# A change to a kernel

A Trainium2 kernel in raw Bass. Each change is traced through the code before it is run; then its result is given, and at the end why.

## The inputs

From the reference program:

~~~python
kernel_name = 'mk_seq_postln_d1_jaxref_r4_d93ed7'
~~~

The reference program's inputs, by name, type and shape:

~~~text
L0_attn_x: float32 [2, 2048, 256]
L0_attn_w_dw: float32 [256, 3]
L0_attn_w_pw: float32 [256, 256]
L0_attn_w_qkv: float32 [768, 256]
L0_attn_w_o: float32 [256, 256]
L0_attn_w_gate: float32 [256, 256]
L0_attn_b_gate: float32 [256]
L0_attn_ln_g: float32 [256]
L0_attn_ln_b: float32 [256]
L0_attn_w_moe_gate: float32 [4, 256]
L0_attn_w1: float32 [4, 1024, 256]
L0_attn_b1: float32 [4, 1024]
L0_attn_w2: float32 [4, 256, 1024]
L0_attn_b2: float32 [4, 256]
L0_ffn_W_router: float32 [256, 8]
L0_ffn_b_router: float32 [8]
L0_ffn_W1: float32 [8, 256, 1024]
L0_ffn_b1: float32 [8, 1024]
L0_ffn_W2: float32 [8, 1024, 256]
L0_ffn_b2: float32 [8, 256]
~~~

## The kernel

This version passes the check below. Parts that the changes do not touch are left out, as marked.

~~~python
from contextlib import ExitStack
import numpy as np
import concourse.bass as bass
from concourse import mybir
ALU = mybir.AluOpType
ACT = mybir.ActivationFunctionType
AX = mybir.AxisListType
F32 = mybir.dt.float32
F16 = mybir.dt.float16
U32 = mybir.dt.uint32
I32 = mybir.dt.int32
P = 128
B, T, D = 2, 2048, 256
NTOK = B * T
KD = D // P
CH = P
NCH = NTOK // CH
BLK = 512
CPB = BLK // CH
# ... lines 20 to 25 stand in the diff
E2 = 8
W1C, W2C = KD * FF, FC * D
WC = W1C + W2C
TILE = 256
CAP = NTOK + 2 * TILE
LEAST = 2 * NTOK // TILE
MOST = LEAST + E2
SCALE = 256.0
INV = 1.0 / SCALE
NR = 8
NG = NCH // NR
EPS = 1e-5
# ... lines 38 to 49 stand in the diff
         "cnt", "idx", "pos"]
R_ACT = ["xhi"]
R_PE = ["xt", "rl", "rk"]
R_POOL = ["veps", "rstd", "keepx", "sent"]
def build(nc, x, xT, small, wdw, rows, moe1, moe1_b, moe2, moe2_b, b2rows, rope, masks, out):
    nc.disable_value_cache = True
    with ExitStack() as ctx:
        def sb(name, shape, dt=F32):
            return ctx.enter_context(nc.sbuf_tensor(name, shape, dt))
# ... lines 59 to 65 left out
        small_hi, small_lo = sb("small_hi", [P, SMALL], F16), sb("small_lo", [P, SMALL], F16)
        w_hi, w_lo = sb("w_hi", [P, E1, WC], F16), sb("w_lo", [P, E1, WC], F16)
# ... lines 68 to 76 left out
        b2_row = sb("b2_row", [P, (E1 + E2) * D], F16)
        rope_s = sb("rope_s", [P, T // CH, 2, DH])
        masks_s = sb("masks_s", [P, masks.shape[1]])
        MO = {}
        o = 0
        for name, n in (("ident", P), ("causal", P), ("block", H // 2 * HE), ("even", 1), ("odd", 1),
                        ("keep", NCH + 1), ("new", NCH + 1), ("iota8", E2), ("base", E2)):
# ... lines 84 to 89 stand in the diff
        px5 = sb("px5", [P, D])
        zeros = px5
        xall = sb("xall", [P, NCH, D])
        xTb = sb("xTb", [P, 2, KD, BLK + 2])
        yT = sb("yT", [P, KD, CH])
        y_hi, y_lo = sb("y_hi", [P, KD, CH], F16), sb("y_lo", [P, KD, CH], F16)
        x2T = sb("x2T", [P, KD, CH + 1])
        x2_hi, x2_lo = sb("x2_hi", [P, KD, CH], F16), sb("x2_lo", [P, KD, CH], F16)
        dT, d_hi, d_lo = yT, y_hi, y_lo
        vext = sb("vext", [P, H, HE])
        x2tok = sb("x2tok", [P, D])
        gz, gt = sb("gz", [P, D]), sb("gt", [P, D])
# ... lines 102 to 110 stand in the diff
        a_hi, a_lo = sb("a_hi", [P, KD, CH], F16), sb("a_lo", [P, KD, CH], F16)
        g2, x3 = gz, sb("x3", [P, D])
        bn, mv, rstd = sb("bn", [P, 6]), sb("mv", [P, 2]), sb("rstd", [P, 1])
        h0 = sb("h0", [P, D])
        hT_hi, hT_lo = sb("hT_hi", [P, 2, KD, BLK], F16), sb("hT_lo", [P, 2, KD, BLK], F16)
        gm, gn, ge, gs, gr = sb("gm", [P, 1]), sb("gn", [P, 1]), sb("ge", [P, E1]), sb("gs", [P, 1]), sb("gr", [P, 1])
        gw = sb("gw", [P, 2, CPB, E1])
        acc = sb("acc", [P, 2, CPB, D])
        s32 = sb("s32", [P, 2, BLK])
        h_hi, h_lo = sb("h_hi", [P, 4, BLK], F16), sb("h_lo", [P, 4, BLK], F16)
        pbn, pmv, prstd = sb("pbn", [P, 6]), sb("pmv", [P, 2]), sb("prstd", [P, 1])
        px_hi, px_lo = sb("px_hi", [P, KD, CH], F16), sb("px_lo", [P, KD, CH], F16)
# ... lines 123 to 125 left out
        m1, m2, m12 = sb("m1", [P, E2]), sb("m2", [P, E2]), sb("m12", [P, E2], F16)
# ... lines 127 to 151 left out
        A = [ps(f"A{i}") for i in range(4)]
# ... lines 153 to 163 left out
        cst = sem("cst")
        b2_act, b2_dve = sem("b2_act"), sem("b2_dve")
        fdve, fact, fpe = sem("fdve"), sem("fact"), sem("fpe")
        tdve, tact, tpe, tpool = sem("tdve"), sem("tact"), sem("tpe"), sem("tpool")
# ... lines 168 to 180 left out
        def at(steps, q, name):
            if steps in (R_DVE, R_ACT, R_PE, R_POOL):
                q = q + 1
            return q * len(steps) + (steps.index(name) + 1)
        def before_chunk(eng, q, *waits, wait=None):
            for s, steps, name in waits:
                if not (isinstance(q, int) and q == 0):
                    wait(s, at(steps, q - 1, name)) if wait else eng.wait_ge(s, at(steps, q - 1, name))
# ... lines 189 to 194 left out
        def _(sp):
# ... lines 196 to 202 left out
            def load_xT(n):
                nb = n if n < NBLK else 0
# ... lines 205 to 236 left out
            sp.dma_start(yg[bass.ds(ng * TILE, E2 * TILE), :].rearrange("(s p) d -> p s d", p=P),
                         zeros[:, :].unsqueeze(1).broadcast_to([P, E2 * TILE // P, D])).then_inc(tail_done, 16)
# ... lines 239 to 260 left out
        def _(pe):
# ... lines 262 to 264 left out
            mm = nc.tensor.matmul
            def three(outp, wl, xl, first=True, last=True):
                n = len(wl[0])
                for k in range(n):
                    for i, (a, b) in enumerate(((0, 0), (0, 1), (1, 0))):
                        ins = mm(outp, wl[a][k], xl[b][k], start=first and k == 0 and i == 0,
                                 stop=last and k == n - 1 and i == 2, skip_group_check=True)
                return ins
            def ks(t, off=0, n=None):
                return [t[:, k, off:off + n] if n else t[:, k, :] for k in range(KD)]
            def front_pw(q):
                pe.wait_ge(fact, at(F_ACT, q, "yhi"))
                pe.wait_ge(fdve, at(F_DVE, q, "ylo"))
                before_chunk(pe, q, (tdve, T_DVE, "kvt"))
                for eh in range(KD):
                    ins = three(A[1][:, eh * P:(eh + 1) * P],
                                [ks(cols(small_hi, PW, D), eh * P, P), ks(cols(small_lo, PW, D), eh * P, P)],
                                [ks(y_hi), ks(y_lo)])
                ins.then_inc(fpe, 1)
            def front_qkv(q):
                pe.wait_ge(fact, at(F_ACT, q, "dhi"))
                pe.wait_ge(fdve, at(F_DVE, q, "dlo"))
                before_chunk(pe, q, (tact, T_ACT, "ahi"), (tdve, T_DVE, "alo"))
# ... lines 288 to 291 left out
                three(A[2][:, D:2 * D], [ks(d_hi), ks(d_lo)],
                      [ks(cols(small_hi, WG, D)), ks(cols(small_lo, WG, D))]).then_inc(fpe, 1)
                before_chunk(pe, q, (tdve, T_DVE, "attn"))
                if not (isinstance(q, int) and q <= 8):
                    pe.wait_ge(rdve, at(R_DVE, q - 9, "cnt"))
                for k in range(KD):
# ... lines 298 to 316 stand in the diff
                for half in range(KD):
                    o = half * H // 2 * HE
# ... lines 319 to 325 stand in the diff
                    ins = mm(A[1][:, half * H // 2 * HE:(half + 1) * H // 2 * HE], phi[:, D + half * P:D + (half + 1) * P],
                             vext[:, half * H // 2:(half + 1) * H // 2, :], start=True, stop=True, skip_group_check=True)
                ins.then_inc(tpe, 1)
            def at_(q):
                pe.wait_ge(tdve, at(T_DVE, q, "attn"))
                for k in range(KD):
                    ins = nc.tensor.transpose(A[2][:, k * P:(k + 1) * P], attn[:, k * P:(k + 1) * P], ident)
                ins.then_inc(tpe, 1)
            def wo(q):
                pe.wait_ge(tact, at(T_ACT, q, "ahi"))
                pe.wait_ge(tdve, at(T_DVE, q, "alo"))
                three(A[3][:, 0:D], [ks(a_hi), ks(a_lo)],
                      [ks(cols(small_hi, WO, D)), ks(cols(small_lo, WO, D))]).then_inc(tpe, 1)
            def ht(q):
                pe.wait_ge(tpool, at(T_POOL, q, "hb"))
                for k in range(KD):
                    ins = nc.tensor.transpose(A[3][:, D + k * P:D + (k + 1) * P], h0[:, k * P:(k + 1) * P], ident)
                ins.then_inc(tpe, 1)
            def lg(q, b, j):
                pe.wait_ge(tact, at(T_ACT, q, "hhi"))
                pe.wait_ge(tdve, at(T_DVE, q, "hlo"))
                s = b % 2
                three(A[3][:, 0:E1], [[t[:, s, k, j * P:(j + 1) * P] for k in range(KD)] for t in (hT_hi, hT_lo)],
                      [ks(cols(small_hi, MG, E1)), ks(cols(small_lo, MG, E1))]).then_inc(tpe, 1)
            def g1(b, n, i):
                e, c, s = n // FC, n % FC, b % 2
                u = i * E1 * FC + n
                if n == 0:
                    pe.wait_ge(tact, at(T_ACT, i * CPB + CPB - 1, "hhi"))
                    pe.wait_ge(tdve, at(T_DVE, i * CPB + CPB - 1, "hlo"))
# ... lines 356 to 361 left out
            def g2_(n, i):
# ... lines 363 to 366 left out
                if c == 0:
# ... lines 368 to 370 left out
                    for t in range(CPB):
                        mm(Yb[t // 2][:, (t % 2) * D:(t % 2 + 1) * D], ones[:, :], b2_row[:, e * D:(e + 1) * D],
                           start=t % 2 == 0, stop=False, skip_group_check=True)
                for t in range(CPB):
                    w = [t2[:, e, W1C + c * D:W1C + (c + 1) * D] for t2 in (w_hi, w_lo)]
                    ins = three(Yb[t // 2][:, (t % 2) * D:(t % 2 + 1) * D],
                                [[h_hi[:, s, t * P:(t + 1) * P]], [h_lo[:, s, t * P:(t + 1) * P]]],
                                [[w[0]], [w[1]]], first=False, last=c == FC - 1)
                ins.then_inc(g2_done, 1)
            def post_xt(p):
                pe.wait_ge(rdve, at(R_DVE, p, "x5"))
                before_chunk(pe, p, (rdve, R_DVE, "cnt"))
                for k in range(KD):
                    ins = nc.tensor.transpose(A[0][:, k * P:(k + 1) * P], px5[:, k * P:(k + 1) * P], ident)
                ins.then_inc(rpe, 1)
# ... lines 386 to 390 left out
            def post_rk(p):
                pe.wait_ge(rdve, at(R_DVE, p, "m12"))
                mm(A[0][:, 2 * D - 2 * E2:2 * D - E2], before[:, :], m12[:, :], start=True, stop=True, skip_group_check=True)
                mm(A[0][:, 2 * D - E2:2 * D], ones[:, :], m12[:, :], start=True, stop=True, skip_group_check=True)\
                    .then_inc(rpe, 1)
            def step(b, i, j, ffn=True, att=True, post=True):
# ... lines 397 to 403 stand in the diff
                        if c == 4: wo(q)
                    if post:
                        p = (i - 1) * CPB + j
                        if c == 4: post_xt(p)
                        if c == 5: post_rl(p)
                        if c == 6: post_rk(p)
                    if att:
                        if c == 6: ht(q); front_qkv(q + 1)
# ... lines 412 to 424 stand in the diff
            for j in range(CPB):
                step(-1, -1, j, ffn=False, post=False)
            for j in range(CPB):
                step(0, 0, j, post=False)
            with pe.Fori(0, (NBLK - 2) // 2) as i:
                for b in (1, 2):
                    for j in range(CPB):
                        step(b, 2 * i + b, j)
            pe.wait_ge(fact, at(F_ACT, NCH, "gt"))
            for j in range(CPB):
                step(NBLK - 1, NBLK - 1, j, att=False)
            for n in (2, 1):
                g2_(E1 * FC - n, NBLK - 1)
            for j in range(CPB):
                step(NBLK, NBLK, j, ffn=False, att=False)
            def transposes(g):
# ... lines 441 to 443 left out
                for s in range(2):
                    for k in range(KD):
                        ins = nc.tensor.transpose(A[0][:, k * TILE + s * P:k * TILE + (s + 1) * P],
                                                  xin[:, s, k * P:(k + 1) * P], ident)
                ins.then_inc(xt_done, 1)
            transposes(0)
            with pe.Fori(0, E2 // 2) as ep:
                for s in range(2):
# ... lines 452 to 456 left out
                    with pe.Fori(0, nt) as t:
# ... lines 458 to 460 left out
                        for n in range(FC + 4):
# ... lines 462 to 469 left out
                            if n >= 4:
# ... lines 471 to 479 left out
                                for r in range(2):
                                    ins = three(Yb[0][:, r * D:(r + 1) * D],
# ... lines 482 to 485 left out
        def _(dve):
# ... lines 487 to 490 left out
            def split_lo(out_, in_, hi, scale=1.0):
                return V.scalar_tensor_tensor(out=out_, in0=in_, scalar=scale, in1=hi, op0=ALU.mult, op1=ALU.subtract)
            def front_conv(q, b, j, i):
                xt = xTb[:, b % 2]
                if j == 0:
                    dve.wait_ge(l_xT, 16 * (i + 1))
                before_chunk(dve, q, (fact, F_ACT, "dhi"), (fdve, F_DVE, "dlo"))
                for tap in range(3):
                    for k in range(KD):
                        src, w = xt[:, k, j * CH + tap:j * CH + tap + CH], wdw_s[:, k * 3 + tap:k * 3 + tap + 1]
                        if tap == 0:
                            V.tensor_scalar(yT[:, k, :], src, w, None, ALU.mult).then_inc(fdve, 1)
                        else:
                            dve.wait_ge(fdve, at(F_DVE, q, f"conv{tap - 1}{'ab'[k]}"))
                            V.scalar_tensor_tensor(out=yT[:, k, :], in0=src, scalar=w, in1=yT[:, k, :],
                                                   op0=ALU.mult, op1=ALU.add).then_inc(fdve, 1)
                dve.wait_ge(fact, at(F_ACT, q, "yhi"))
                dve.wait_ge(fdve, at(F_DVE, q, "conv2b"))
                before_chunk(dve, q, (fpe, F_PE, "gate"))
                split_lo(y_lo[:, :, :], yT[:, :, :], y_hi[:, :, :]).then_inc(fdve, 1)
            def front_x2(q, b, j):
                xt = xTb[:, b % 2]
                before_chunk(dve, q, (fpe, F_PE, "x2t"), (fact, F_ACT, "x2hi"), (fdve, F_DVE, "delta"))
                if isinstance(q, int) and q == 0:
                    V.memset(x2T[:, :, 0:1], 0.0).then_inc(fdve, 1)
                else:
                    V.tensor_scalar(x2T[:, :, 0:1], x2T[:, :, CH:CH + 1], MO["keep"][:, bass.ds(q, 1)], None,
                                    ALU.mult).then_inc(fdve, 1)
                dve.wait_ge(fpe, at(F_PE, q, "pw"))
                dve.wait_ge(fdve, at(F_DVE, q, "halo"))
                V.scalar_tensor_tensor(out=x2T[:, :, 1:CH + 1], in0=A[1][:, 0:D].rearrange("p (k n) -> p k n", k=KD),
                                       scalar=INV, in1=xt[:, :, 2 + j * CH:2 + j * CH + CH],
                                       op0=ALU.mult, op1=ALU.add).then_inc(fdve, 1)
                dve.wait_ge(fdve, at(F_DVE, q, "x2"))
                V.scalar_tensor_tensor(out=x2T[:, :, 0:1], in0=x2T[:, :, 1:2], scalar=MO["new"][:, bass.ds(q, 1)],
                                       in1=x2T[:, :, 0:1], op0=ALU.mult, op1=ALU.add).then_inc(fdve, 1)
                dve.wait_ge(fdve, at(F_DVE, q, "first"))
                V.tensor_tensor(dT[:, :, :], x2T[:, :, 1:CH + 1], x2T[:, :, 0:CH], ALU.subtract).then_inc(fdve, 1)
                dve.wait_ge(fact, at(F_ACT, q, "x2hi"))
                before_chunk(dve, q, (fpe, F_PE, "v"))
                split_lo(x2_lo[:, :, :], x2T[:, :, 1:CH + 1], x2_hi[:, :, :]).then_inc(fdve, 1)
                dve.wait_ge(fact, at(F_ACT, q, "dhi"))
                dve.wait_ge(fdve, at(F_DVE, q, "delta"))
                split_lo(d_lo[:, :, :], dT[:, :, :], d_hi[:, :, :]).then_inc(fdve, 1)
            def front_phi(q, c):
                cos = rope_s[:, bass.ds(c, 1), 0, :].broadcast_to([P, 2 * H, DH])
                sin = rope_s[:, bass.ds(c, 1), 1, :].broadcast_to([P, 2 * H, DH])
                qk = A[1][:, :].rearrange("p (h d) -> p h d", d=DH)
                dve.wait_ge(fpe, at(F_PE, q, "qk"))
                before_chunk(dve, q, (fdve, F_DVE, "phi"), (tpe, T_PE, "at"))
                V.tensor_tensor(r1[:, :].rearrange("p (h d) -> p h d", d=DH), qk, cos, ALU.mult).then_inc(fdve, 1)
                r2v = r2[:, :].rearrange("p (h d) -> p h d", d=DH)
                V.tensor_tensor(r2v[:, :, 0:DH:2], qk[:, :, 1:DH:2], sin[:, :, 0:DH:2], ALU.mult).then_inc(fdve, 1)
                V.tensor_tensor(r2v[:, :, 1:DH:2], qk[:, :, 0:DH:2], sin[:, :, 1:DH:2], ALU.mult).then_inc(fdve, 1)
                dve.wait_ge(fdve, at(F_DVE, q, "rot_sin_b"))
                V.tensor_tensor(rq[:, :], r1[:, :], r2[:, :], ALU.add).then_inc(fdve, 1)
                dve.wait_ge(fdve, at(F_DVE, q, "rot"))
                V.tensor_scalar(phm[:, :], rq[:, :], 0.0, None, ALU.min).then_inc(fdve, 1)
            def front_phi2(q):
                dve.wait_ge(fact, at(F_ACT, q, "vext"))
                before_chunk(dve, q, (fact, F_ACT, "gt"), (tdve, T_DVE, "x3"))
                V.scalar_tensor_tensor(out=gz[:, :], in0=A[2][:, D:2 * D], scalar=INV, in1=rows_s[:, 0:D],
                                       op0=ALU.mult, op1=ALU.add).then_inc(fdve, 1)
                dve.wait_ge(fact, at(F_ACT, q, "phiexp"))
# ... lines 555 to 565 stand in the diff
            def tail_mask(q):
                dve.wait_ge(tpe, at(T_PE, q, "score"))
                before_chunk(dve, q, (tpe, T_PE, "av"))
                for j in range(4):
                    V.tensor_tensor(sm[:, j, :, :], A[j][:, :].rearrange("p (m n) -> p m n", m=4),
                                    causal.unsqueeze(1).broadcast_to([P, 4, CH]), ALU.mult).then_inc(tdve, 1)
            def tail_attn(q):
                o = A[0][:, 0:H * HE].rearrange("p (h e) -> p h e", e=HE)
                dve.wait_ge(tpe, at(T_PE, q, "av"))
                before_chunk(dve, q, (tdve, T_DVE, "attn"), (tpe, T_PE, "at"))
                V.tensor_scalar(den[:, :].unsqueeze(2), o[:, :, DH:HE], 1e-6, None, ALU.add).then_inc(tdve, 1)
                dve.wait_ge(tdve, at(T_DVE, q, "den"))
                V.reciprocal(rden[:, :], den[:, :]).then_inc(tdve, 1)
                dve.wait_ge(tdve, at(T_DVE, q, "rden"))
                V.tensor_tensor(attn[:, :].rearrange("p (h d) -> p h d", d=DH), o[:, :, 0:DH],
                                rden[:, :].unsqueeze(2).broadcast_to([P, H, DH]), ALU.mult).then_inc(tdve, 1)
                dve.wait_ge(tpe, at(T_PE, q, "kv"))
                V.tensor_tensor(kvt[:, :, :], A[1][:, 0:H * HE].rearrange("p (k n) -> p k n", k=KD),
                                MO["block"].unsqueeze(1).broadcast_to([P, KD, H // 2 * HE]), ALU.mult).then_inc(tdve, 1)
                dve.wait_ge(tdve, at(T_DVE, q, "kvt"))
                V.tensor_tensor(state[:, :, :], state[:, :, :], kvt[:, :, :], ALU.add).then_inc(tdve, 1)
            def tail_alo(q):
                dve.wait_ge(tact, at(T_ACT, q, "ahi"))
                before_chunk(dve, q, (tpe, T_PE, "wo"))
                split_lo(a_lo[:, :, :], A[2][:, 0:D].rearrange("p (k n) -> p k n", k=KD), a_hi[:, :, :]).then_inc(tdve, 1)
            def norm(sem_, steps, q, bn_, mv_, src, names):
                V.bn_stats(bn_[:, :], src).then_inc(sem_, 1)
# ... lines 593 to 595 left out
            def tail_x3(q):
                dve.wait_ge(tpe, at(T_PE, q, "wo"))
                dve.wait_ge(fact, at(F_ACT, q, "gt"))
                V.scalar_tensor_tensor(out=g2[:, :], in0=gt[:, :], scalar=1.0, in1=A[3][:, 0:D],
                                       op0=ALU.add, op1=ALU.mult).then_inc(tdve, 1)
                dve.wait_ge(tdve, at(T_DVE, q, "g2"))
                dve.wait_ge(fact, at(F_ACT, q, "x2tok"))
                before_chunk(dve, q, (tpool, T_POOL, "rstd"))
                V.scalar_tensor_tensor(out=x3[:, :], in0=g2[:, :], scalar=0.5 * INV, in1=x2tok[:, :],
                                       op0=ALU.mult, op1=ALU.add).then_inc(tdve, 1)
                dve.wait_ge(tdve, at(T_DVE, q, "x3"))
                norm(tdve, T_DVE, q, bn, mv, x3[:, :], ("bn",))
            def tail_h0(q):
                dve.wait_ge(tpool, at(T_POOL, q, "rstd"))
                dve.wait_ge(tdve, at(T_DVE, q, "aggr"))
                before_chunk(dve, q, (tpe, T_PE, "ht"))
                V.tensor_scalar(h0[:, :], x3[:, :], mv[:, 0:1], rstd[:, 0:1], ALU.subtract, ALU.mult).then_inc(tdve, 1)
            def tail_hlo(q, b, j):
                dve.wait_ge(tact, at(T_ACT, q, "hhi"))
                split_lo(hT_lo[:, b % 2, :, j * CH:(j + 1) * CH], A[3][:, D:2 * D].rearrange("p (k n) -> p k n", k=KD),
                         hT_hi[:, b % 2, :, j * CH:(j + 1) * CH]).then_inc(tdve, 1)
            def tail_gmax(q):
                dve.wait_ge(tpe, at(T_PE, q, "lg"))
                before_chunk(dve, q, (tdve, T_DVE, "gw"), (tact, T_ACT, "gexp"))
                V.tensor_reduce(gm[:, :], A[3][:, 0:E1], AX.X, ALU.max).then_inc(tdve, 1)
                dve.wait_ge(tdve, at(T_DVE, q, "gmax"))
                V.tensor_scalar(gn[:, :], gm[:, :], -INV, None, ALU.mult).then_inc(tdve, 1)
            def tail_gate(q, b, j):
                dve.wait_ge(tact, at(T_ACT, q, "gexp"))
# ... lines 625 to 637 left out
            def comb(e, b, i):
                dve.wait_ge(g2_done, (i * E1 + e + 1) * FC)
                for t in range(CPB):
                    if e == 0:
                        dve.wait_ge(tpool, at(T_POOL, i * CPB + t, "xres"))
                        dve.wait_ge(tdve, at(T_DVE, i * CPB + t, "gw"))
# ... lines 644 to 646 left out
                    V.scalar_tensor_tensor(out=a, in0=Yb[t // 2][:, (t % 2) * D:(t % 2 + 1) * D],
                                           scalar=gw[:, b % 2, t, e:e + 1], in1=a,
                                           op0=ALU.mult, op1=ALU.add).then_inc(comb_done, 1)
# ... lines 650 to 653 left out
            def post_x5(p, b, j):
                dve.wait_ge(rpool, at(R_POOL, p, "rstd"))
                dve.wait_ge(rdve, at(R_DVE, p, "aggr"))
                before_chunk(dve, p, (rpe, R_PE, "xt"), (rpool, R_POOL, "sent"))
                V.tensor_scalar(px5[:, :], acc[:, b % 2, j, :],
                                pmv[:, 0:1], prstd[:, 0:1], ALU.subtract, ALU.mult).then_inc(rdve, 1)
            def post_xlo(p):
                dve.wait_ge(ract, at(R_ACT, p, "xhi"))
                before_chunk(dve, p, (rpe, R_PE, "rl"))
                split_lo(px_lo[:, :, :], A[0][:, 0:D].rearrange("p (k n) -> p k n", k=KD), px_hi[:, :, :]).then_inc(rdve, 1)
            def post_route(p):
                dve.wait_ge(rpe, at(R_PE, p, "rl"))
                before_chunk(dve, p, (rdve, R_DVE, "pos"))
                V.scalar_tensor_tensor(out=plg[:, :], in0=A[0][:, D:D + E2], scalar=INV, in1=rows_s[:, 3 * D:3 * D + E2],
                                       op0=ALU.mult, op1=ALU.add).then_inc(rdve, 1)
# ... lines 669 to 676 left out
                V.tensor_scalar(m1[:, :], MO["iota8"], topi[:, 0:1], None, ALU.is_equal).then_inc(rdve, 1)
                V.tensor_scalar(m2[:, :], MO["iota8"], topi[:, 1:2], None, ALU.is_equal).then_inc(rdve, 1)
                dve.wait_ge(rdve, at(R_DVE, p, "m2"))
                before_chunk(dve, p, (rpe, R_PE, "rk"))
                V.tensor_tensor(m12[:, :], m1[:, :], m2[:, :], ALU.add).then_inc(rdve, 1)
            def post_rank(p):
                dve.wait_ge(rpe, at(R_PE, p, "rk"))
                before_chunk(dve, p, (rdve, R_DVE, "cnt"))
                V.tensor_tensor(rank[:, :], A[0][:, 2 * D - 2 * E2:2 * D - E2], count[:, :], ALU.add).then_inc(rdve, 1)
                dve.wait_ge(rdve, at(R_DVE, p, "rank"))
                for n, m in enumerate((m1, m2)):
                    V.tensor_tensor_reduce(junk[:, n, :], m[:, :], rank[:, :], 1.0, 0.0, ALU.mult, ALU.add,
# ... lines 689 to 693 left out
            def step(b, i, j, ffn=True, att=True, post=True, w_split=False):
                q = (i + 1) * CPB + j
                nb, nj = b + 1 + (j == CPB - 1), (j + 1) % CPB
                p = (i - 1) * CPB + j
                for c in range(FC):
                    if ffn and c == 2:
                        if j > 0:
                            comb(j - 1, b, i)
# ... lines 702 to 708 stand in the diff
                        if c == 4: tail_x3(q)
                        if c == 5: tail_h0(q)
                    if post:
                        if c == 2: post_norm(p, b - 1, j, i - 1)
                        if c == 3: post_x5(p, b - 1, j)
                        if c == 4: post_xlo(p)
                        if c == 5: post_route(p)
                        if c == 6: post_rank(p)
                    if att:
                        if c == 6: tail_hlo(q, b + 1, j); front_phi(q + 1, row_chunk(q + 1))
                        if c == 7: tail_gmax(q); front_phi2(q + 1); tail_gate(q, b + 1, j)
                    if w_split:
                        if c == 1: split_half_lo(2 * j)
# ... lines 722 to 727 stand in the diff
            V.memset(mhalf[:, :], -0.5).then_inc(cst, 1)
# ... lines 729 to 738 stand in the diff
                split_lo(small_lo[:, n * W1C:n * W1C + w], stage[:, n, 0:w], small_hi[:, n * W1C:n * W1C + w], SCALE)\
                    .then_inc(small_split, 1)
            nb = (E1 + E2) * D
            dve.wait_ge(b2_act, 1)
            split_lo(b2_l, b2_f[:, 0:nb], b2_h, SCALE).then_inc(b2_dve, 1)
            dve.wait_ge(b2_dve, 1)
            V.tensor_scalar(b2_h, b2_h, b2_f[:, nb:nb + 1], None, ALU.mult).then_inc(b2_dve, 1)
            dve.wait_ge(b2_dve, 2)
            V.scalar_tensor_tensor(out=b2_row[0:2, :], in0=b2_l, scalar=b2_f[:, nb + 1:nb + 2], in1=b2_h,
                                   op0=ALU.mult, op1=ALU.add).then_inc(b2_dve, 1)
            front_conv(0, 0, 0, 0)
# ... lines 750 to 755 stand in the diff
                step(0, 0, j, post=False)
            dve.wait_ge(z_done, 16 * E2)
            with dve.Fori(0, (NBLK - 2) // 2) as i:
                for b in (1, 2):
                    for j in range(CPB):
                        step(b, 2 * i + b, j)
            for j in range(CPB):
                step(NBLK - 1, NBLK - 1, j, att=False)
            comb(E1 - 1, NBLK - 1, NBLK - 1)
            for j in range(CPB):
                step(NBLK, NBLK, j, ffn=False, att=False)
            chain = [0]
            def link(ins):
                chain[0] += 1
                ins.then_inc(cnt_chain, 1)
                dve.wait_ge(cnt_chain, chain[0])
            dve.wait_ge(rdve, at(R_DVE, NCH - 1, "pos"))
            link(V.tensor_tensor(cf[:, :], count[:, :], MO["base"], ALU.subtract))
# ... lines 774 to 783 left out
            link(V.tensor_scalar(shift[:, :], tabf[:, E2:2 * E2], float(TILE), None, ALU.mult))
# ... lines 785 to 817 left out
            def sums(i):
                for r in range(NR):
# ... lines 820 to 822 left out
                    for a in range(2):
                        V.scalar_tensor_tensor(out=xr, in0=rows8[:, r, a, :], scalar=wt[:, a, bass.ds(n, 1)], in1=xr,
                                               op0=ALU.mult, op1=ALU.add).then_inc(sum_done, 1)
# ... lines 826 to 830 left out
            def norms(i, g):
                for r in range(NR):
                    n = i * NR + r
                    V.tensor_scalar(fin[:, g, r, :], xall[:, bass.ds(n, 1), :].rearrange("p a d -> p (a d)"),
                                    fmv[:, r, 0:1], frs[:, r:r + 1], ALU.subtract, ALU.mult).then_inc(normed, 1)
# ... lines 836 to 842 left out
        def _(act):
# ... lines 844 to 846 left out
            def copy(out_, in_, scale=1.0):
                return S.activation(out_, in_, ACT.Copy, scale=scale)
            def front_yhi(q):
                act.wait_ge(fdve, at(F_DVE, q, "conv2b"))
                before_chunk(act, q, (fpe, F_PE, "gate"), (fdve, F_DVE, "dlo"))
                copy(y_hi[:, :, :], yT[:, :, :]).then_inc(fact, 1)
            def front_x2(q):
                act.wait_ge(fdve, at(F_DVE, q, "x2"))
                before_chunk(act, q, (fpe, F_PE, "gate"))
                copy(x2_hi[:, :, :], x2T[:, :, 1:CH + 1]).then_inc(fact, 1)
                act.wait_ge(fdve, at(F_DVE, q, "delta"))
                copy(d_hi[:, :, :], dT[:, :, :]).then_inc(fact, 1)
            def front_evac(q):
                act.wait_ge(fpe, at(F_PE, q, "x2t"))
                before_chunk(act, q, (tpe, T_PE, "kv"), (tdve, T_DVE, "x3"))
                copy(vext[:, :, 0:DH], A[2][:, 0:D].rearrange("p (h d) -> p h d", d=DH), INV).then_inc(fact, 1)
                copy(x2tok[:, :], A[0][:, D:2 * D]).then_inc(fact, 1)
            def front_exp(q):
                act.wait_ge(fdve, at(F_DVE, q, "phimin"))
                before_chunk(act, q, (fdve, F_DVE, "phi"))
                S.activation(phe[:, :], phm[:, :], ACT.Exp).then_inc(fact, 1)
            def front_gt(q):
# ... lines 869 to 879 stand in the diff
                copy(a_hi[:, :, :], A[2][:, 0:D].rearrange("p (k n) -> p k n", k=KD)).then_inc(tact, 1)
            def tail_hhi(q, b, j):
                act.wait_ge(tpe, at(T_PE, q, "ht"))
                copy(hT_hi[:, b % 2, :, j * CH:(j + 1) * CH],
                     A[3][:, D:2 * D].rearrange("p (k n) -> p k n", k=KD)).then_inc(tact, 1)
            def tail_gexp(q):
                act.wait_ge(tdve, at(T_DVE, q, "ngmax"))
                act.wait_ge(tpe, at(T_PE, q, "lg"))
                S.activation(ge[:, :], A[3][:, 0:E1], ACT.Exp, bias=gn[:, 0:1], scale=INV, accum_out=gs[:, 0:1])\
                    .then_inc(tact, 1)
            def silu(n, i):
# ... lines 891 to 900 left out
                copy(h_hi[:, n % 4, :], s32[:, n % 2, :]).then_inc(hhi_done, 1)
            def post_xhi(p):
                act.wait_ge(rpe, at(R_PE, p, "xt"))
                before_chunk(act, p, (rpe, R_PE, "rl"))
                copy(px_hi[:, :, :], A[0][:, 0:D].rearrange("p (k n) -> p k n", k=KD)).then_inc(ract, 1)
            def step(b, i, j, ffn=True, att=True, post=True, w_split=False):
# ... lines 907 to 913 stand in the diff
                    if post and c == 4:
# ... lines 915 to 921 stand in the diff
            def split_half_hi(n):
                act.wait_ge(l_stage[n % 2], 16 * (n // 2 + 2))
                if n == 4:
                    act.wait_ge(b2_dve, 3)
                copy(w_hi[:, n // 2, (n % 2) * W1C:(n % 2 + 1) * W1C], stage[:, n % 2, :], SCALE).then_inc(whi_done, 1)
            for n in range(2):
# ... lines 928 to 931 left out
                copy(small_hi[:, n * W1C:n * W1C + w], stage[:, n, 0:w], SCALE).then_inc(small_split, 1)
            act.wait_ge(l_const, 16 * 7)
            copy(b2_h, b2_f[:, 0:(E1 + E2) * D], SCALE).then_inc(b2_act, 1)
            front_yhi(0)
            front_x2(0)
            act.wait_ge(cst, 1)
            copy(vext[:, :, DH:HE], ones[:, 0:H].unsqueeze(2)).then_inc(b2_act, 1)
# ... lines 939 to 944 stand in the diff
                step(0, 0, j, post=False)
            with act.Fori(0, (NBLK - 2) // 2) as i:
                for b in (1, 2):
                    for j in range(CPB):
                        step(b, 2 * i + b, j)
            for j in range(CPB):
                step(NBLK - 1, NBLK - 1, j, att=False)
            for j in range(CPB):
                step(NBLK, NBLK, j, ffn=False, att=False)
            act.wait_ge(rdve, at(R_DVE, NCH - 1, "dlt"))
            S.activation(wexp[:, :], dlt[:, :], ACT.Exp).then_inc(wexp_done, 1)
            def tile_hi(g):
# ... lines 957 to 959 left out
                copy(xt_hi[:, :, :], A[0][:, :].rearrange("p (k n) -> p k n", k=KD)).then_inc(xthi_done, 1)
            act.wait_ge(tab_ready, 1)
            tile_hi(0)
            with act.Fori(0, E2) as e:
                nt = act.value_load(tab[0:1, bass.ds(e, 1)], min_val=1, max_val=NTOK // TILE)
                tb = act.value_load(tab[0:1, bass.ds(e + E2, 1)], min_val=0, max_val=MOST)
                with act.Fori(0, nt) as t:
                    g = act.snap(tb + t)
                    for c in range(FC):
# ... lines 969 to 978 left out
                        copy(u_hi[:, c, :], u32t[:, c % 4, :]).then_inc(uhi_done, 1)
# ... lines 980 to 984 left out
        def _(pool):
            pool.sem_inc(rpool, len(R_POOL))
            G = nc.gpsimd
            def wait(s, value):
                pool.wait_ge(s, value)
                pool.sem_inc(passed, 1)
            def split(src, hi, lo, waits):
                k = 3 * (waits - 2 * E1)
                G.tensor_scalar(src, src, SCALE, 1.0, ALU.mult, ALU.mult).then_inc(wch, 1)
                wait(wch, k + 1)
                G.tensor_copy(hi, src).then_inc(wch, 1)
                wait(wch, k + 2)
                G.tensor_tensor(lo, src, hi, ALU.subtract).then_inc(wch, 1)
                wait(wch, k + 3)
                pool.sem_inc(stage_used, 1)
                pool.sem_inc(w_ready, 1)
            def tail(q, b, j):
                wait(tdve, at(T_DVE, q, "x3"))
                if not (isinstance(q, int) and q < 2 * CPB):
                    wait(rdve, at(R_DVE, q - 2 * CPB, "x5"))
                G.tensor_tensor(acc[:, b % 2, j, :], xall[:, bass.ds(q, 1), :].rearrange("p a d -> p (a d)"), x3[:, :],
                                ALU.add).then_inc(tpool, 1)
                wait(tdve, at(T_DVE, q, "aggr"))
                before_chunk(pool, q, (tdve, T_DVE, "h0"), wait=wait)
                G.tensor_scalar(rstd[:, :], mv[:, 1:2], EPS, 1.0, ALU.add, ALU.mult).then_inc(tpool, 1)
                wait(tpool, at(T_POOL, q, "veps"))
                G.tensor_tensor(rstd[:, :], rstd[:, :], mhalf[:, :], ALU.pow).then_inc(tpool, 1)
                wait(tdve, at(T_DVE, q, "h0"))
                G.tensor_tensor(h0[:, :], h0[:, :], rows_s[:, D:2 * D], ALU.mult).then_inc(tpool, 1)
                wait(tpool, at(T_POOL, q, "hg"))
                G.tensor_tensor(h0[:, :], h0[:, :], rows_s[:, 2 * D:3 * D], ALU.add).then_inc(tpool, 1)
            def post_rstd(p):
                wait(rdve, at(R_DVE, p, "aggr"))
                before_chunk(pool, p, (rdve, R_DVE, "x5"), wait=wait)
                G.tensor_scalar(prstd[:, :], pmv[:, 1:2], EPS, 1.0, ALU.add, ALU.mult).then_inc(rpool, 1)
                wait(rpool, at(R_POOL, p, "veps"))
                G.tensor_tensor(prstd[:, :], prstd[:, :], mhalf[:, :], ALU.pow).then_inc(rpool, 1)
            def post_keep(p):
                wait(rdve, at(R_DVE, p, "x5"))
                G.tensor_copy(xall[:, bass.ds(p, 1), :].rearrange("p a d -> p (a d)"), px5[:, :]).then_inc(rpool, 1)
            def post_scatter(p):
                wait(rdve, at(R_DVE, p, "idx"))
                for n in range(2):
                    G.indirect_dma_start(xg[:, :], bass.IndirectOffsetOnAxis(idx[:, n:n + 1], 0), px5[:, :], None)\
                        .then_inc(scat, 16)
                wait(scat, 32 * (p + 1))
                pool.sem_inc(rpool, 1)
            def step(b, i, j, ffn=True, att=True, post=True):
# ... lines 1033 to 1035 left out
                if att:
                    if j == 0:
                        wait(l_x, 16 * (i + 2))
# ... lines 1039 to 1041 left out
            def split_half(n):
                wait(l_stage[n % 2], 16 * (n // 2 + 2))
                hi, lo = (w[:, 0, (n % 2) * W1C:(n % 2 + 1) * W1C] for w in (e_hi, e_lo))
                split(stage[:, n % 2, :], hi, lo, n)
            for n in range(2):
                wait(small_split, 2 * (n + 1))
                pool.sem_inc(stage_used, 1)
            wait(cst, 2)
            for j in range(CPB):
                step(-1, -1, j, ffn=False, post=False)
                for n in range(2):
                    wait(w_ready, 2 * j + n + 1)
# ... lines 1054 to 1056 left out
            wait(z_done, 16 * E2)
# ... lines 1058 to 1099 left out
def _layout(a):
    f = {k: np.ascontiguousarray(np.asarray(v)) for k, v in a.items()}
    part = lambda m: m.reshape(KD, P, -1).transpose(1, 0, 2).reshape(P, -1)
    at, ff = "L0_attn_", "L0_ffn_"
# ... lines 1104 to 1127 left out
    keep = (chunks % (T // CH) != 0).astype(np.float32)
# ... lines 1129 to 1147 left out
~~~

## The check

Each version is built for the chip and then run in the instruction-level simulator with its race detector on. The run must end, and the outputs must be finite and agree with the reference within bounds. A version can fail by a data race, a semaphore race, a deadlock, NaN or inf, wrong values, a read of memory that it has not written, or a refusal by the build. The simulator fills memory that was never written with NaN and refuses most reads of bytes that still belong to an earlier tile.

## Change 1, to the kernel above

~~~diff
--- before.py
+++ after.py
@@ -20,6 +20,7 @@
 NBLK = NTOK // BLK
 BPB = T // BLK
 H, DH = 16, 16
+NP = 4 * H * DH
 HE = DH + 1
 E1, FF = 4, 1024
 FC = FF // P
@@ -38,12 +39,13 @@
 PW, QKV, WO, WG, MG, RT = 0, 512, 2048, 2560, 3072, 3080
 SMALL = 3096
 F_DVE = ["conv0a", "conv0b", "conv1a", "conv1b", "conv2a", "conv2b", "ylo", "halo", "x2", "first",
-         "delta", "x2lo", "dlo", "rot_cos", "rot_sin_a", "rot_sin_b", "rot", "phimin", "gz", "phi"]
-F_ACT = ["yhi", "x2hi", "dhi", "vext", "x2tok", "phiexp", "gt"]
+         "delta", "x2lo", "dlo", "rot_cos", "rot_sin_a", "rot_sin_b", "rot", "phimin", "gz", "phi",
+         "qlo", "klo"]
+F_ACT = ["yhi", "x2hi", "dhi", "vext", "x2tok", "phiexp", "gt", "qhi", "khi"]
 F_PE = ["pw", "qk", "v", "gate", "x2t"]
-T_DVE = ["qx0", "qx1", "keep", "mask0", "mask1", "mask2", "mask3", "den", "rden", "attn", "kvt",
+T_DVE = ["kS", "keep", "mask0", "mask1", "mask2", "mask3", "den", "rden", "attn", "kvt",
          "kvadd", "alo", "g2", "x3", "bn", "aggr", "h0", "hlo", "gmax", "ngmax", "rsum", "gw"]
-T_ACT = ["qT", "kT", "ahi", "hhi", "gexp"]
+T_ACT = ["qS", "qT", "ahi", "hhi", "gexp"]
 T_PE = ["phit", "score", "av", "kv", "at", "wo", "ht", "lg"]
 T_POOL = ["xres", "veps", "rstd", "hg", "hb"]
 R_DVE = ["bn", "aggr", "x5", "xlo", "lg", "top", "dlt", "topi", "m1", "m2", "m12", "rank", "p1", "p2",
@@ -84,6 +86,7 @@
             MO[name] = masks_s[:, o:o + n]
             o += n
         ident, causal = MO["ident"], MO["causal"]
+        ident16 = sb("ident16", [P, P], F16)
         before = sb("before", [P, P], F16)
         ones = sb("ones", [P, P], F16)
         mhalf = sb("mhalf", [P, 1])
@@ -102,9 +105,11 @@
         r1, r2, rq = sb("r1", [P, 2 * D]), sb("r2", [P, 2 * D]), sb("rq", [P, 2 * D])
         phm, phe = r1, r2
         phi = sb("phi", [P, 2 * D])
-        kTs, qTs = (r2[:, n * D:(n + 1) * D].rearrange("p (k n) -> p k n", k=KD) for n in range(2))
-        qx = r1[:, :].rearrange("p (k a n) -> p k a n", k=KD, a=2)
+        qTs = r2[:, D:2 * D].rearrange("p (k n) -> p k n", k=KD)
         sm = sb("sm", [P, 4, 4, CH])
+        parts = sm[:, :, :, :].rearrange("p a b n -> p (a b n)").bitcast(F16)
+        qp, kp = (parts[:, n * NP:(n + 1) * NP].rearrange("p (h c d) -> p h c d", c=4, d=DH) for n in range(2))
+        qS, kS = (parts[:, n * NP:(n + 1) * NP].rearrange("p (g n) -> p g n", n=CH) for n in (2, 3))
         state, kvt = sb("state", [P, KD, H // 2 * HE]), sb("kvt", [P, KD, H // 2 * HE])
         den, rden = sb("den", [P, H]), sb("rden", [P, H])
         attn = rq[:, 0:D]
@@ -298,19 +303,24 @@
                     ins = nc.tensor.transpose(A[0][:, D + k * P:D + (k + 1) * P], x2T[:, k, 1:CH + 1], ident)
                 ins.then_inc(fpe, 1)
             def phit(q):
-                pe.wait_ge(fdve, at(F_DVE, q, "phi"))
+                pe.wait_ge(fdve, at(F_DVE, q, "klo"))
+                pe.wait_ge(fact, at(F_ACT, q, "khi"))
                 before_chunk(pe, q, (tdve, T_DVE, "gmax"), (tact, T_ACT, "gexp"))
-                for n in range(4):
+                for src, bank in ((parts[:, 0:NP], A[1]), (parts[:, NP:2 * NP], A[2])):
+                    for g in range(H // 2):
+                        nc.tensor.transpose(bank[:, :].bitcast(F16)[:, g * P:(g + 1) * P], src[:, g * P:(g + 1) * P],
+                                            ident16[:, :])
+                for n in range(KD):
                     ins = nc.tensor.transpose(A[3][:, n * P:(n + 1) * P], phi[:, n * P:(n + 1) * P], ident)
                 ins.then_inc(tpe, 1)
             def score(q):
-                pe.wait_ge(tact, at(T_ACT, q, "kT"))
-                pe.wait_ge(tdve, at(T_DVE, q, "qx1"))
+                pe.wait_ge(tact, at(T_ACT, q, "qT"))
+                pe.wait_ge(tdve, at(T_DVE, q, "kS"))
                 pe.wait_ge(fact, at(F_ACT, q, "x2tok"))
-                for half in range(KD):
-                    for j in range(4):
-                        ins = mm(A[j][:, half * D:(half + 1) * D], kTs[32 * j:32 * j + 32, half, :],
-                                 qx[32 * j:32 * j + 32, half, :, :], start=True, stop=True, skip_group_check=True)
+                for h in range(H):
+                    bank, o, r = (h % 2) * 2 + h // 8, (h % 8) // 2 * CH, (h % 2) * 64
+                    ins = mm(A[bank][:, o:o + CH], kS[r:r + 3 * DH, h // 2, :], qS[r:r + 3 * DH, h // 2, :],
+                             start=True, stop=True, skip_group_check=True)
                 ins.then_inc(tpe, 1)
             def av(q):
                 pe.wait_ge(tdve, at(T_DVE, q, "mask3"))
@@ -319,7 +329,7 @@
                     mm(A[0][:, o:o + H // 2 * HE], qTs[:, half, :], state[:, half, :],
                        start=half == 0, stop=False, skip_group_check=True)
                     for h8 in range(H // 2):
-                        ins = mm(A[0][:, o + h8 * HE:o + (h8 + 1) * HE], sm[:, h8 // 2, half * 2 + h8 % 2, :],
+                        ins = mm(A[0][:, o + h8 * HE:o + (h8 + 1) * HE], sm[:, (h8 % 2) * 2 + half, h8 // 2, :],
                                  vext[:, half * H // 2 + h8, :], start=False, stop=True, skip_group_check=True)
                 ins.then_inc(tpe, 1)
                 for half in range(KD):
@@ -397,7 +407,6 @@
                 q = (i + 1) * CPB + j
                 for c in range(FC):
                     if att:
-                        if c == 0: phit(q)
                         if c == 1: score(q)
                         if c == 2: av(q)
                         if c == 3: at_(q); front_pw(q + 1)
@@ -412,13 +421,15 @@
                         if c == 7: lg(q, b + 1, j)
                     if ffn:
                         g1(b, j * FC + c, i)
+                    if att and c == 0: phit(q)
+                    if ffn:
                         n = j * FC + c - 2
                         if n >= 0:
                             g2_(n, i)
                         elif not (isinstance(i, int) and i == 0):
                             g2_(n + E1 * FC, i - 1)
             pe.wait_ge(small_split, 4)
-            pe.wait_ge(cst, 7)
+            pe.wait_ge(cst, 9)
             pe.wait_ge(l_const, 16 * 7)
             front_pw(0)
             front_qkv(0)
@@ -555,11 +566,15 @@
                 before_chunk(dve, q, (tpe, T_PE, "kv"))
                 V.scalar_tensor_tensor(out=phi[:, :], in0=rq[:, :], scalar=0.0, in1=phe[:, :],
                                        op0=ALU.max, op1=ALU.add).then_inc(fdve, 1)
-            def tail_qx(q):
-                dve.wait_ge(tact, at(T_ACT, q, "qT"))
-                before_chunk(dve, q, (tpe, T_PE, "score"))
-                for par, name in enumerate(("even", "odd")):
-                    V.tensor_scalar(qx[:, :, par, :], qTs, MO[name], None, ALU.mult).then_inc(tdve, 1)
+            def front_lo(q):
+                dve.wait_ge(fact, at(F_ACT, q, "khi"))
+                dve.wait_ge(fdve, at(F_DVE, q, "phi"))
+                for n, (t, lo) in enumerate(((qp, 2), (kp, 1))):
+                    split_lo(t[:, :, lo, :], phi[:, n * D:(n + 1) * D].rearrange("p (h d) -> p h d", d=DH), t[:, :, 0, :])\
+                        .then_inc(fdve, 1)
+            def tail_kS(q):
+                dve.wait_ge(tpe, at(T_PE, q, "phit"))
+                V.tensor_copy(kS, A[2][:, :].bitcast(F16).rearrange("p (g n) -> p g n", n=CH)).then_inc(tdve, 1)
                 before_chunk(dve, q, (tdve, T_DVE, "kvadd"), (tpe, T_PE, "av"))
                 V.tensor_scalar(state[:, :, :], state[:, :, :], MO["keep"][:, bass.ds(q, 1)], None,
                                 ALU.mult).then_inc(tdve, 1)
@@ -702,7 +717,7 @@
                         elif not (isinstance(i, int) and i == 0):
                             comb(E1 - 1, b - 1, i - 1)
                     if att:
-                        if c == 0: tail_qx(q); front_conv(q + 1, nb, nj, i + 1 + (j == CPB - 1))
+                        if c == 0: tail_kS(q); front_conv(q + 1, nb, nj, i + 1 + (j == CPB - 1))
                         if c == 1: tail_mask(q)
                         if c == 2: tail_attn(q)
                         if c == 3: tail_alo(q); front_x2(q + 1, nb, nj)
@@ -722,6 +737,7 @@
                         if c == 4: split_half_lo(2 * j + 1)
                     if ffn:
                         hlo(j * FC + c, i)
+                    if att and c == 7: front_lo(q + 1)
             def row_chunk(q):
                 return q % (T // CH)
             V.memset(ones[:, :], 1.0).then_inc(cst, 1)
@@ -729,10 +745,12 @@
             V.memset(state[:, :, :], 0.0).then_inc(cst, 1)
             V.memset(zeros[:, :], 0.0).then_inc(cst, 1)
             V.memset(b2_row[:, :], 0.0).then_inc(cst, 1)
+            V.memset(parts, 0.0).then_inc(cst, 1)
             dve.wait_ge(l_const, 16 * 7)
             V.tensor_tensor(before[:, :], causal, ident, ALU.subtract).then_inc(cst, 1)
             V.tensor_copy(count[:, :], MO["base"]).then_inc(cst, 1)
-            dve.wait_ge(cst, 7)
+            V.tensor_copy(ident16[:, :], ident).then_inc(cst, 1)
+            dve.wait_ge(cst, 9)
             for n in range(2):
                 w = W1C if n == 0 else SMALL - W1C
                 dve.wait_ge(small_split, n * 2 + 1)
@@ -750,6 +768,7 @@
             front_x2(0, 0, 0)
             front_phi(0, 0)
             front_phi2(0)
+            front_lo(0)
             for j in range(CPB):
                 step(-1, -1, j, ffn=False, post=False, w_split=True)
             for j in range(CPB):
@@ -869,11 +888,16 @@
                 act.wait_ge(fdve, at(F_DVE, q, "gz"))
                 before_chunk(act, q, (tdve, T_DVE, "g2"))
                 S.activation(gt[:, :], gz[:, :], ACT.Tanh, scale=0.5).then_inc(fact, 1)
+            def front_hi(q):
+                act.wait_ge(fdve, at(F_DVE, q, "phi"))
+                before_chunk(act, q, (tpe, T_PE, "av"))
+                for n, to in enumerate((qp[:, :, 0:2, :], kp[:, :, 0:3:2, :])):
+                    copy(to, phi[:, n * D:(n + 1) * D].rearrange("p (h d) -> p h d", d=DH).unsqueeze(2)
+                         .broadcast_to([P, H, 2, DH])).then_inc(fact, 1)
             def tail_T(q):
                 act.wait_ge(tpe, at(T_PE, q, "phit"))
-                before_chunk(act, q, (tpe, T_PE, "av"))
+                copy(qS, A[1][:, :].bitcast(F16).rearrange("p (g n) -> p g n", n=CH)).then_inc(tact, 1)
                 copy(qTs[:, :, :], A[3][:, 0:D].rearrange("p (k n) -> p k n", k=KD)).then_inc(tact, 1)
-                copy(kTs[:, :, :], A[3][:, D:2 * D].rearrange("p (k n) -> p k n", k=KD)).then_inc(tact, 1)
             def tail_ahi(q):
                 act.wait_ge(tpe, at(T_PE, q, "at"))
                 before_chunk(act, q, (tpe, T_PE, "wo"), (tdve, T_DVE, "alo"))
@@ -907,7 +931,6 @@
                 q = (i + 1) * CPB + j
                 for c in range(FC):
                     if att:
-                        if c == 0: tail_T(q)
                         if c == 3: tail_ahi(q); front_x2(q + 1)
                         if c == 6: tail_hhi(q, b + 1, j); front_evac(q + 1)
                         if c == 7: front_exp(q + 1); tail_gexp(q); front_gt(q + 1)
@@ -915,7 +938,8 @@
                         post_xhi((i - 1) * CPB + j)
                     if ffn:
                         silu(j * FC + c, i)
-                    if att and c == 0: front_yhi(q + 1)
+                    if att and c == 0: tail_T(q); front_yhi(q + 1)
+                    if att and c == 7: front_hi(q + 1)
                     if w_split:
                         if c == 1: split_half_hi(2 * j)
                         if c == 4: split_half_hi(2 * j + 1)
@@ -939,6 +963,7 @@
             front_evac(0)
             front_exp(0)
             front_gt(0)
+            front_hi(0)
             for j in range(CPB):
                 step(-1, -1, j, ffn=False, post=False, w_split=True)
             for j in range(CPB):
~~~

### Trace

1. Hunks in order.
 - `NP` = 4·16·16 = 1024.
 - Step lists: F_DVE gains qlo and klo; F_ACT gains qhi and khi; T_DVE has kS for qx0 and qx1; T_ACT is qS, qT, ahi, hhi, gexp.
 - `ident16`, an fp16 identity of 256 B per partition.
 - `kTs` and `qx` go; `qTs` stays at `r2[:, D:2*D]`; `parts` is `sm` seen as fp16, holding qp, kp, qS, kS.
 - PE `phit`: 16 fp16 transposes into A[1] and A[2], two fp32 ones into A[3].
 - PE `score`: 16 matmuls of 48 rows. `av`: new `sm` index.
 - PE order: `phit` after `g1`; cst wait 9.
 - DVE: `tail_kS`, `front_lo`, a memset of `parts`, the `ident16` copy.
 - ACT: `front_hi`, `tail_T` after `silu`, calls for chunk 0.

2. Layout. `sm` has 4·4·128 = 2048 fp32, so 4096 fp16. qp is 0:1024, kp 1024:2048, qS 2048:3072, kS 3072:4096, which are exactly sm[0] to sm[3]. A transpose of 128 columns covers heads 2g and 2g+1 at 64 columns each, so its output row is (h%2)·64 + slot·16 + d. Eight blocks of 128 fp16 fill 2048 B, one PSUM bank. Input, identity and output are all fp16, and unit-step even runs that start on a 4-byte boundary, as these do, land correctly under the Trainium skill's PSUM page. ACT and DVE only read fp16 from PSUM, which that page allows.

3. Arithmetic. q slots 0, 1, 2 hold hi, hi, lo; k slots hold hi, lo, hi (`0:3:2` gives 0 and 2, `lo` is 1). The 48-row sum is khi·qhi + klo·qhi + khi·qlo. Only lo·lo is dropped. `score` puts head h in bank (h%2)·2 + h//8, block (h%8)//2. For h = 11: bank 3, block 1. `av` with half 1, h8 3 reads sm[:, 3, 1]. For h = 6: bank 1·0 + 0 = 0, block 3; `av` reads sm[:, 0, 3]. These agree.

4. Can two row tiles meet in one bank? Even heads start at row 0 and write A[0] or A[1]; odd heads start at row 64 and write A[2] or A[3]. A 48-row operand fits in the 64-row half from either start. The collision the PSUM page warns of between row tiles does not arise. The next use of A[0], `av`, waits for mask3, which waits for `score`.

5. Counts. cst: ones, mhalf, state, zeros, b2_row, parts, before, count, ident16 make 9. Both waits say 9, and the earlier thresholds 1 and 2 still mean ones and mhalf. fdve: gz, phi, then `front_lo` twice, then the next conv. fact: phiexp, gt, qhi, khi, then yhi. `tail_kS` gives kS and keep; `tail_T` gives qS and qT. Each order matches its list, at chunk 0 and in the steps.

6. Is A[1] or A[2] still being read when `phit(q)` writes? `phit` waits for klo, past rot_sin_b (A[1]) and gz (A[2]), and for khi, past vext (A[2]). The old tail readers ahi and alo of q-1 were awaited in `front_qkv(q)`. A[3] is covered by gmax and gexp of q-1. `score` overwrites the banks only after kS (A[2] read), qT (A[1] and A[3] read, ACT in order) and x2tok (A[0] read).

7. WAR on `sm`. `front_hi(q)` waits for av(q-1), the last reader, before writing qp and kp. `front_lo(q)` waits for khi and phi, so its read of slot 0 is of finished data. qS and kS are written after phit(q), which follows av(q-1) on PE; TensorE matmuls complete in order. Masks of q write all four quarters only after score(q), and score follows phit. Closed.

8. `r2` and `phi`. `qTs` shares bytes with phe. ACT writes qTs after phit(q), which is behind phi(q), the reader of phe. The next r2 write in `front_phi(q+1)` waits for at(q), behind av(q). phi(q+1) waits for kv(q); `phit(q)` waited for khi and klo, so both split readers finished. `r1` now only serves phm; phi waits for phiexp before r1 is reused.

9. Deadlock at the turn j=0, c=7 to j=1, c=0. PE c=7: lg, g1(7), g2_(5). ACT c=7: exp, gexp, gt, silu(7), front_hi. DVE c=7: gmax, phi2, gate, hlo(7), front_lo. khi needs phi and av(q-1), both earlier; klo needs khi. PE c=0: g1(8), then phit waits for klo. ACT silu(8) needs g1(8), now ahead of phit, then tail_T. DVE tail_kS needs phit, then front_conv needs yhi, which ACT issues after tail_T. hlo(8) follows. g2_(6) comes after phit and needs only h data of chunk 6. No cycle in the printed lines; the slot waits inside g1 and silu are left out. For the last front, q = NCH, av(NCH-1) has been issued, so front_hi and front_lo end.

10. Slot 3 of qp and kp: who writes it? The memset gives 0 for q = 0. From q = 1 it holds mask results of q-1, fp32 words read as fp16. For head 0 this is fp16 48:64, fp32 words 24:32. The low halves of masked scores are effectively arbitrary, so some have exponent 31 and read as NaN or inf. Do they spread? In out = in.T @ identity, column m of the input reaches only row m of the output, even if multiplied by zeros. Slot 3 becomes rows 48:64 and 112:128. `tail_T` and `tail_kS` copy these rows into qS and kS, but `score` reads only r to r+48. Then the masks overwrite them. So no consumed value is touched. These are written bytes, so it is not an uninitialised read. Non-finite intermediate values do exist in A[1], A[2], qS and kS; a check on every instruction's values would stop at phit(1) or its copies. The stated requirement is on the outputs, so this remains a risk.

11. Operands. `front_hi` output is [P,16,2,16] with a zero-step input; three free dims are expressible. `split_lo` has SBUF inputs that start at partition 0. Precision: phi is positive and unscaled; the fp16 residual keeps absolute error near 1e-7, ordinary for this kernel's splits. Growth in SBUF is 256 B.

12. Whether some left-out tail buffer aliases `sm` cannot be seen. Weighing: ordering, counts and head mapping close. The riskiest new access is the transpose of slot 3 with stale mask bits; `kS[r:r + 3 * DH, ...]` and `qS[r:r + 3 * DH, ...]` close it for the values. The forecast is a pass, with a NaN noticed on the way as the main alternative.

Verdict before the run: it passes the check (chance of passing: 68 in 100).

### Result

The version produced NaN or inf.

~~~text
NonfiniteError: A2 has 336 nan elements, 0.25634765625%
~~~

## Trying a fix

Step 10 found this fault. A2 receives the transposes of kp; seen as fp16 it holds 128·1024 = 131072 elements, and 336 of them is 0.25634765625%. Their source is slot 3, so finite slot 3 values are needed before every phit.

~~~diff
--- before.py
+++ after.py
@@ -892,7 +892,7 @@
                 act.wait_ge(fdve, at(F_DVE, q, "phi"))
                 before_chunk(act, q, (tpe, T_PE, "av"))
-                for n, to in enumerate((qp[:, :, 0:2, :], kp[:, :, 0:3:2, :])):
+                for n, to in enumerate((qp, kp)):
                     copy(to, phi[:, n * D:(n + 1) * D].rearrange("p (h d) -> p h d", d=DH).unsqueeze(2)
-                         .broadcast_to([P, H, 2, DH])).then_inc(fact, 1)
+                         .broadcast_to([P, H, 4, DH])).then_inc(fact, 1)
             def tail_T(q):
                 act.wait_ge(tpe, at(T_PE, q, "phit"))
~~~

Each chunk now fills all four slots with the high half. `front_lo` overwrites slot 2 of qp and slot 1 of kp only after khi, so the two writers are ordered, and slot 3 stays finite. `score` still reads 48 rows. Counts and space are unchanged, and the wait for av of the previous chunk covers the wider write. Remaining risks are a later deadlock beside the feed-forward steps or a precision miss that the early stop hid; both look modest. Chance of passing: 86 in 100.

The patched version passed the check.

The run confirms that finite values in slot 3 end the refusal, and no fault that the early stop had hidden shows; the patched version was not run on a chip. The patch needs no new waits or counts and keeps the whole change. It makes only padding finite that `score` never reads, so it quiets the check and changes no value that the kernel uses. Its cost is that the two ACT copies of `front_hi` write four slots instead of two. `V.memset(parts, 0.0)` now looks redundant, though no run tested its removal.

## Why change 1 failed

The check lists "NaN or inf" without limiting it to the outputs, and `tail_T` and `tail_kS` copy all rows of A[1] and A[2], so here every fp16 value that `phit` transposes into them must be finite, padding included, in each chunk. Before the change `phit` transposed only `phi`, rewritten whole as fp32 for each chunk, and `av` read `sm` only as the fp32 that the masks had just written.

On a chip the values are unused: with the Trainium skill's tensor-engine page giving `in.T @ identity`, a bad input column reaches only its own output row, and `kS[r:r + 3 * DH, ...]` skips rows 48:64 and 112:128. Only the checker objects (not run on a chip).

The trace in hindsight. Step 10 found the exact cause, and even named a stop at `phit(1)` or its copies. It then set this aside with "The stated requirement is on the outputs", and step 12 carried that into the forecast. The assumption was that intermediates on which no output depends are not inspected, although the check lists "NaN or inf" as a failure of its own, apart from wrong values.

The likelihood was not computed either. Slot 3 of kp has 16 heads × 16 × 128 = 32768 fp16 values, half of them low halves. With somewhat over half of those unmasked and about one pattern in 32 having exponent 31, some three hundred are expected in the bank, close to the reported count. So the event was near certain, not a side risk.

The confinement in step 10 to rows that `score` does not read holds and agrees with the small count. The row tiles of step 4 and the counts of step 5 hold too, and the patched version passed with both unchanged.

Step 8 has a slip that did not decide the result. It says that `r1` now only serves phm, but `front_phi` also writes the cosine product (`rot_cos`) there. The reuse is still ordered, because `front_phi` of the next chunk waits for phi, which waits for phiexp.

To carry over. When a buffer is reused under a narrower dtype and a transpose covers padding that is cleared only once, check who rewrites that padding before each later read, and treat non-finite intermediates as a failure when the check lists NaN or inf without limiting it to outputs, even if no output depends on them.
